# A change to a kernel

A Trainium2 kernel in raw Bass. Each change is traced through the code before it is run; then its result is given, and at the end why.

## The inputs

From the reference program:

~~~python
kernel_name = 'mk_early_fusion_embed_d2_tok_img768_r4_d2dcd6'
~~~

The reference program's inputs, by name, type and shape:

~~~text
x: float32 [2, 3, 64, 64]
x_txt: int32 [2, 512]
itok_BS_0_15: int32 [2, 512]
itok_BS_0_3: int32 [2, 512]
itok_BS_0_9999: int32 [2, 512]
itok_BS_0_2047: int32 [2, 512]
fside_BS_age_tau: float32 [2, 512]
fside_BS_delays_tau: float32 [2, 512]
L0_tok_W0: float32 [64, 48]
L0_tok_b0: float32 [64]
L0_tok_W1: float32 [64, 192]
L0_tok_b1: float32 [64]
L0_tok_W2: float32 [64, 768]
L0_tok_b2: float32 [64]
L0_tok_Wf: float32 [192, 192]
L0_tok_bf: float32 [192]
L0_tok_idx0: int32 [4096]
L0_tok_idx1: int32 [1024]
L0_tok_idx2: int32 [256]
L0_txt_word_table: float32 [8000, 192]
L0_txt_modalities_table: float32 [16, 192]
L0_txt_seg_table: float32 [4, 192]
L0_txt_npi_table: float32 [2500, 192]
L0_txt_posi_table: float32 [512, 192]
L0_txt_age_w: float32 [1, 191]
L0_txt_age_b: float32 [191]
L0_txt_age_w0: float32 [1, 1]
L0_txt_age_b0: float32 [1]
L0_txt_delay_w: float32 [1, 191]
L0_txt_delay_b: float32 [191]
L0_txt_delay_w0: float32 [1, 1]
L0_txt_delay_b0: float32 [1]
L0_txt_ln_gamma: float32 [192]
L0_txt_ln_beta: float32 [192]
L0_attn_W_in: float32 [192, 902]
L0_attn_conv_w: float32 [512, 4]
L0_attn_conv_b: float32 [512]
L0_attn_dt_bias: float32 [6]
L0_attn_A_log: float32 [6]
L0_attn_D: float32 [6]
L0_attn_norm_w: float32 [384]
L0_attn_W_out: float32 [384, 192]
L0_ffn_Wr: float32 [8, 192]
L0_ffn_W1: float32 [8, 768, 192]
L0_ffn_b1: float32 [8, 768]
L0_ffn_W2: float32 [8, 192, 768]
L0_ffn_b2: float32 [8, 192]
L0_ffn_sW1: float32 [768, 192]
L0_ffn_sb1: float32 [768]
L0_ffn_sW2: float32 [192, 768]
L0_ffn_sb2: float32 [192]
L1_attn_w_qkv: float32 [192, 576]
L1_attn_b_qkv: float32 [576]
L1_attn_scale: float32 [12]
L1_attn_w_proj: float32 [192, 192]
L1_attn_b_proj: float32 [192]
L1_ffn_gate_weight: float32 [16, 192]
L1_ffn_Wg: float32 [16, 768, 192]
L1_ffn_Wu: float32 [16, 768, 192]
L1_ffn_Wd: float32 [16, 192, 768]
L1_ffn_Ws_g: float32 [384, 192]
L1_ffn_Ws_u: float32 [384, 192]
L1_ffn_Ws_d: float32 [192, 384]
~~~

## The kernel

This version passes the check below. Parts that the changes do not touch are left out, as marked.

~~~python
from contextlib import ExitStack
import numpy as np
import concourse.bass as bass
from concourse import mybir
F32 = mybir.dt.float32
BF16 = mybir.dt.bfloat16
I32 = mybir.dt.int32
U32 = mybir.dt.uint32
ACT = mybir.ActivationFunctionType
ALU = mybir.AluOpType
AX = mybir.AxisListType
P = 128
B = 2
D = 192
DT = D - P
IMG_TOK, TXT_TOK = 256, 512
S = IMG_TOK + TXT_TOK
T = B * S // P
TB = S // P
TI = IMG_TOK // P
CH = 512
NC = B * S // CH
GP, EMB = 16, 64
# ... lines 24 to 26 left out
WORD_V, MOD_V, SEG_V, NPI_V, POSI_V = 8000, 16, 4, 2500, 512
NTT = B * TXT_TOK // P
DI, DS, NH, HD = 384, 64, 6, 64
XBC = DI + 2 * DS
E0, H0 = 8, 768
M0 = H0 // P
AH, AD = 12, 16
AG = 3
HALF = S // 2
NEG = -1.0e30
E1, FE, FS = 16, 768, 384
CAP = 192
HC = CAP // 2
M1, MS = FE // P, FS // P
INV_2PI = float(np.float32(1.0 / (2.0 * np.pi)))
TWO_PI_HI = 6.28125
TWO_PI_LO = float(np.float32(2.0 * np.pi - 6.28125))
ROUND = 12582912.0
PI = float(np.nextafter(np.float32(np.pi), np.float32(0)))
def text_tile(j):
    return (j // (NTT // B)) * TB + TI + j % (NTT // B)
def build(nc, a, out):
    with ExitStack() as ctx:
        def sb(name, shape, dt=F32):
            return ctx.enter_context(nc.sbuf_tensor(name, shape, dt))
        def sem(name):
            return ctx.enter_context(nc.semaphore(name))
        def dram(name, shape):
            return nc.dram_tensor(name, shape, F32, kind="Internal").ap()
        ps = ctx.enter_context(nc.psum_tensor("ps", [P, 8, CH], F32))
        h = sb("h", [P, T, D])
        xn = sb("xn", [P, T, D])
        xT0 = sb("xT0", [P, B * S])
        xT1 = sb("xT1", [DT + 1, B * S])
# ... lines 61 to 65 left out
        ident = sb("ident", [P, P])
        identb = sb("identb", [P, P], BF16)
        negd = sb("negd", [P, P], BF16)
        negd0 = sb("negd0", [P, P], BF16)
        xn_rows = dram("xn_rows", [B * S, D])
        arena = sb("arena", [P, 13312])
        arena2 = sb("arena2", [P, 18432])
        def view(base, off, shape, rows=P):
            n = int(np.prod(shape))
            ap = base[0:rows, off:off + n]
            if len(shape) == 2:
                ap = ap.rearrange("p (a b) -> p a b", b=shape[1])
            elif len(shape) == 3:
                ap = ap.rearrange("p (a b c) -> p a b c", b=shape[1], c=shape[2])
            return ap
# ... lines 81 to 155 left out
        gtm = sb("gtm", [P, T, E0])
        iota8 = sb("iota8", [P, T, E0])
        gT = view(arena2, 0, [B * S], rows=E0 + 1)
        b2all = view(arena2, 1536, [D], rows=E0 + 1)
        qT = view(arena, 0, [AG, B * S])
        kT = view(arena, 4608, [AG, B * S])
        wq0 = view(arena2, 0, [3, 384])
        wq1 = view(arena2, 1152, [3, 384], rows=DT + 1)
        va = view(arena2, 2304, [T, 384])
        oT = view(arena2, 6912, [AG, B * S])
        pbuf = view(arena2, 11520, [3, S])
        wproj = view(arena2, 13824, [AG, D])
        mxw = view(arena2, 14400, [TB, P])
        bsel = view(arena2, 15168, [P])
        qscale = view(arena2, 15296, [AG])
        rec = view(arena2, 15300, [S])
        gw0 = sb("gw0", [P, E1])
        gw1 = sb("gw1", [DT, E1])
        sc = view(arena, 0, [B * S], rows=E1)
# ... lines 175 to 196 left out
        ld_qkv, ld_share = map(sem, "ld_qkv ld_share".split())
        ld_exp = [sem(f"ld_exp_{i}") for i in range(2)]
        consts, masks, vstep, vchain, achain, idx_ok = map(
            sem, "consts masks vstep vchain achain idx_ok".split())
# ... lines 201 to 213 left out
        lg_ps, lg_d, lg_e, gates_ok, gT_ps, gT_sb, b2_ps, up_ps, up_sb, dn_ps, h_moe = map(
            sem, "lg_ps lg_d lg_e gates_ok gT_ps gT_sb b2_ps up_ps up_sb dn_ps h_moe".split())
        pv_done = sem("pv_done")
        qkv_ps, qkv_sb, s_ps, s_max, m_T, q_aug, st_ps, p_sb, o_ps, o_sb, r_ps, o_n, pr_ps, h_att = map(
            sem, "qkv_ps qkv_sb s_ps s_max m_T q_aug st_ps p_sb o_ps o_sb r_ps o_n pr_ps h_att".split())
        sc_ps, sc_sb, topk, tk_ps, tk_sb, sh_ps, sh_g, sh_h, shd_ps, h_sh = map(
            sem, "sc_ps sc_sb topk tk_ps tk_sb sh_ps sh_g sh_h shd_ps h_sh".split())
        xn_out, base_out = sem("xn_out"), sem("base_out")
# ... lines 222 to 226 left out
        def _(sp):
            def load(dst, src, s):
                sp.dma_start(dst, src).then_inc(s, 16)
            def bcast(row, n):
                return row.partition_broadcast(n)
# ... lines 232 to 268 left out
            load(gw1[:], a["gwT"][P:D], ld_router)
            sp.wait_ge(h_txt, NTT)
            sp.wait_ge(t12_sb, 2)
            sp.wait_ge(y12_sb, 1)
            sp.wait_ge(h_img, 4)
            load(b2all, a["b2all"], ld_b2)
            for e in range(E0 + 1):
                if e >= 2:
                    sp.wait_ge(dn_ps, T * (e - 1))
                s = ld_up0[e % 2]
                load(upw0[:, e % 2], a["up0"][e, 0:P], s)
                load(upw1[:, e % 2], a["up0"][e, P:D + 1], s)
                load(dnw[:, e % 2].rearrange("p (k n) -> p k n", n=D),
                     a["down0"][e].rearrange("(k p) n -> p k n", p=P), s)
            sp.wait_ge(h_ssm, T)
            sp.wait_ge(h_moe, T)
            for k in range(3):
                load(wq0[:, k], a["w_qkv"][k, 0:P], ld_qkv)
                load(wq1[:, k], a["w_qkv"][k, P:D + 1], ld_qkv)
            load(wproj, a["w_proj"].rearrange("(g p) n -> p g n", p=P), ld_qkv)
            load(bsel, a["bsel"], ld_qkv)
            load(qscale, a["qscale"], ld_qkv)
            sp.wait_ge(o_sb, 2 * AG)
            for k in range(2):
                load(sgw0[:, k], a["shared_up"][k, 0:P], ld_share)
                load(sgw1[:, k], a["shared_up"][k, P:D], ld_share)
            load(sdw, a["shared_down"].rearrange("(k p) n -> p k n", p=P), ld_share)
            sp.wait_ge(ln_x[3], T)
            sp.dma_start(xn_rows.rearrange("(t p) d -> p t d", p=P), xn[:]).then_inc(xn_out, 16)
            def expert_weights(e):
                s = ld_exp[e % 2]
                for k in range(2):
                    load(ew0[:, e % 2, k * FE:(k + 1) * FE], a["expert_up"][e, k, 0:P], s)
                    load(ew1[:, e % 2, k * FE:(k + 1) * FE], a["expert_up"][e, k, P:D], s)
                load(edw[:, e % 2].rearrange("p (k n) -> p k n", n=D),
                     a["expert_down"][e].rearrange("(k p) n -> p k n", p=P), s)
            sp.wait_ge(pr_ps, T)
            expert_weights(0)
            expert_weights(1)
            sp.wait_ge(h_sh, T)
            sp.dma_start(out.rearrange("b (t p) d -> p (b t) d", p=P), h[:]).then_inc(base_out, 16)
            for e in range(2, E1):
                sp.wait_ge(ed_ps, e - 1)
                expert_weights(e)
            sp.wait_ge(xn_out, 16)
            sp.wait_ge(base_out, 16)
        @block.gpsimd
        def _(pool):
            g = nc.gpsimd
            g.memset(ident[:], 0.0).then_inc(consts, 1)
            g.memset(negd[:], 0.0).then_inc(consts, 1)
            g.memset(mhalf[:], -0.5).then_inc(consts, 1)
            g.iota(pcol[:], [[P, N1 // P]], base=0, channel_multiplier=1,
                   allow_small_or_imprecise_dtypes=True).then_inc(consts, 1)
            g.iota(iota8[:], [[0, T], [1, E0]], base=0, channel_multiplier=0,
                   allow_small_or_imprecise_dtypes=True).then_inc(consts, 1)
            pool.wait_ge(consts, 5)
            g.affine_select(out=ident[:], in_=ident[:], compare_op=ALU.not_equal, fill=1.0, base=0,
                            pattern=[[-1, P]], channel_multiplier=1).then_inc(consts, 1)
            g.affine_select(out=negd[:], in_=negd[:], compare_op=ALU.not_equal, fill=NEG, base=0,
                            pattern=[[-1, P]], channel_multiplier=1).then_inc(consts, 1)
            pool.wait_ge(idx_ok, 1)
            tabs = [a["word_table"], a["npi_table"], a["posi_table"]]
            for j in range(NTT):
# ... lines 333 to 337 left out
            for c in range(2 * GP):
# ... lines 339 to 342 left out
                ).then_inc(pix_in, 16)
            pool.wait_ge(emb_var, 1)
            g.tensor_tensor(rstd[:, 0:NTT], vare[:, 0:NTT], mhalf[:, 0:NTT], ALU.pow).then_inc(emb_rstd, 1)
            for k in range(4):
                pool.wait_ge(ln_var[k], 1)
                g.tensor_tensor(rstd[:], vare[:], mhalf[:], ALU.pow).then_inc(ln_rstd[k], 1)
                if k == 0:
                    for i in range(TB):
                        pool.wait_ge(ssm_var, i + 1)
                        g.tensor_tensor(srs[:], ssq[:], mhalf[:, 0:2], ALU.pow).then_inc(ssm_rs, 1)
            def gather(e):
                if e >= 2:
                    pool.wait_ge(x_T, e - 1)
                for k in range(2):
                    g.indirect_dma_start(
                        out=xg[:, e % 2, k * D:(k + 1) * D], out_offset=None, in_=xn_rows,
                        in_offset=bass.IndirectOffsetOnAxis(ap=slot_id[:, k, e:e + 1], axis=0),
                    ).then_inc(xg_in[e % 2], 16)
            pool.wait_ge(xn_out, 16)
            pool.wait_ge(tk_sb, 2)
            gather(0)
            gather(1)
            out_rows = out.rearrange("b s d -> (b s) d")
            pool.wait_ge(base_out, 16)
            for e in range(E1):
                pool.wait_ge(e_y, 2 * (e + 1))
                if e >= 1:
                    pool.wait_ge(added, 32 * e)
                for k in range(2):
                    g.indirect_dma_start(
# ... lines 373 to 375 left out
                if e + 2 < E1:
                    gather(e + 2)
            pool.wait_ge(added, 32 * E1)
        @block.vector
        def _(dve):
            v = nc.vector
            n = [0]
            def link(ins):
                n[0] += 1
                ins.then_inc(vchain, 1)
                dve.wait_ge(vchain, n[0])
            v.memset(xT1[DT:DT + 1, :], 1.0).then_inc(vstep, 1)
            v.memset(gates[:, :, E0:E0 + 1], 0.2)
            dve.wait_ge(ld_idx, 32)
# ... lines 390 to 397 left out
            link(v.tensor_scalar(msneg, msneg, 0.0, mscon[:, 1:2], ALU.max, ALU.min))
            v.tensor_scalar(ms1h, msneg, mscon[:, 2:3], None, ALU.is_equal).then_inc(ms_hot, 1)
            dve.wait_ge(ld_img, 16 * 15)
            for lo, hi, lim in ((0, N1, N1), (N1, N1 + N2, N2)):
# ... lines 402 to 519 left out
                def heads(x):
                    return x.rearrange("p (n d) -> p n d", d=HD)
                def per_head(k):
                    return coef[:, k].unsqueeze(2).to_broadcast([P, NH, HD])
# ... lines 524 to 545 left out
            v.tensor_copy(topf[:], topi[:, :, 0:2])
            v.tensor_tensor(gex[:], top[:, :, 1], top[:, :, 0], ALU.subtract).then_inc(lg_d, 1)
            dve.wait_ge(lg_e, 1)
            link(v.tensor_scalar(gate2[:, :, 1], gex[:], 1.0, None, ALU.add))
            link(v.reciprocal(gate2[:, :, 0], gate2[:, :, 1]))
            link(v.tensor_tensor(gate2[:, :, 1], gate2[:, :, 0], gex[:], ALU.mult))
            def wide(x):
                return x.unsqueeze(2).to_broadcast([P, T, E0])
# ... lines 554 to 556 left out
            link(v.tensor_tensor(gtm[:], gtm[:], wide(gate2[:, :, 1]), ALU.mult))
            v.tensor_tensor(gates[:, :, 0:E0], gates[:, :, 0:E0], gtm[:], ALU.add).then_inc(gates_ok, 1)
            for c in range(NC):
                dve.wait_ge(gT_ps, c + 1)
                v.tensor_copy(gT[:, c * CH:(c + 1) * CH], ps[0:E0 + 1, c, :]).then_inc(gT_sb, 1)
            for t in range(T):
                if t % 2 == 0:
                    dve.wait_ge(b2_ps, t + 2)
                link(v.tensor_tensor(h[:, t], h[:, t], ps[:, t // 2, (t % 2) * D:(t % 2 + 1) * D], ALU.add))
            v.memset(mxw, 0.0).then_inc(vstep, 1)
            for e in range(E0 + 1):
                for t in range(T):
                    u = e * T + t
# ... lines 570 to 572 left out
            layer_norm(2, h_moe, T * (E0 + 1))
            v.tensor_copy(identb[:], ident[:]).then_inc(masks, 1)
            v.tensor_copy(negd0[:], negd[:]).then_inc(masks, 1)
            dve.wait_ge(masks, 2)
            v.memset(negd0[0:1, 0:1], 0.0).then_inc(masks, 1)
            dve.wait_ge(ld_qkv, 9 * 16)
            for g in range(AG):
                for c in range(NC):
                    n0 = 2 * (g * NC + c)
                    dve.wait_ge(qkv_ps, n0 + 1)
                    v.tensor_scalar(qT[:, g, c * CH:(c + 1) * CH], ps[:, n0 % 8, :], qscale[:, g:g + 1], None,
                                    ALU.mult).then_inc(qkv_sb, 1)
                    dve.wait_ge(qkv_ps, n0 + 2)
                    v.tensor_copy(kT[:, g, c * CH:(c + 1) * CH], ps[:, (n0 + 1) % 8, :]).then_inc(qkv_sb, 1)
            for t in range(T):
                n0 = 2 * AG * NC + t
                dve.wait_ge(qkv_ps, n0 + 1)
                v.tensor_copy(va[:, t], ps[:, n0 % 8, 0:384]).then_inc(qkv_sb, 1)
            dve.wait_ge(vstep, 2)
            for G in range(B * AG):
                b, g = G // AG, G % AG
                if G >= 1:
                    dve.wait_ge(m_T, G)
                for qi in range(TB):
                    for s in range(4):
                        u = (G * TB + qi) * 4 + s
                        dve.wait_ge(s_ps, u + 1)
                        v.tensor_reduce(mxw[:, qi, 32 * s + AD:32 * s + AD + 1], ps[:, (0, 4)[u % 2]:(0, 4)[u % 2] + 2, 0:HALF],
                                        AX.XY, ALU.max, negate=True).then_inc(s_max, 1)
                dve.wait_ge(m_T, G + 1)
                cols = slice(b * S, (b + 1) * S)
                v.tensor_tensor(qT[:, g, cols].rearrange("p (a b) -> p a b", a=2), qT[:, g, cols].rearrange("p (a b) -> p a b", a=2),
                                ps[:, 6:8, 0:HALF], ALU.add).then_inc(q_aug, 1)
                dve.wait_ge(o_ps, G + 1)
                ov = oT[:, g, cols].rearrange("p (a b) -> p a b", a=2)
                v.tensor_copy(ov, ps[:, 2:4, 0:HALF]).then_inc(o_sb, 1)
                dve.wait_ge(r_ps, G + 1)
                link(v.reciprocal(rec.rearrange("p (a b) -> p a b", a=2), ps[:, 6:8, 0:HALF]))
                v.tensor_tensor(oT[:, g, cols], oT[:, g, cols], rec, ALU.mult).then_inc(o_n, 1)
            for t in range(T):
                dve.wait_ge(pr_ps, t + 1)
                v.tensor_tensor(h[:, t], h[:, t], ps[:, t % 4, 0:D], ALU.add).then_inc(h_att, 1)
            layer_norm(3, h_att, T)
            dve.wait_ge(sc_sb, NC)
            def top8(r):
                o = slice(8 * r, 8 * r + 8)
                link(v.max(tval[:, o], sc))
                link(v.max_index(tidx[:, o], tval[:, o], sc))
                link(v.match_replace(sc, tval[:, o], sc, -1.0))
            def shared_product(u):
                dve.wait_ge(sh_g, u + 1)
                m, c = u // NC, u % NC
                v.tensor_tensor(shT[:, m, c * CH:(c + 1) * CH], ssg[:, u % 2], ps[:, 2 * (u % 2) + 1, :],
                                ALU.mult).then_inc(sh_h, 1)
# ... lines 627 to 652 left out
        def _(act):
# ... lines 654 to 657 left out
            def transposed(k):
                for c in range(NC):
                    act.wait_ge(ln_T[k], c + 1)
                    sc_.copy(xT0[:, c * CH:(c + 1) * CH], ps[:, c, :]).then_inc(ln_sb[k], 1)
                    sc_.copy(xT1[0:DT, c * CH:(c + 1) * CH], ps[0:DT, 3 + c, :]).then_inc(ln_sb[k], 1)
# ... lines 663 to 666 left out
            sc_.activation(dta[:], dtv[:], ACT.Exp).then_inc(dt_done, 1)
            act.wait_ge(dt_done, 1)
            sc_.activation(dta[:], dta[:], ACT.Ln, bias=1.0).then_inc(dt_done, 1)
            act.wait_ge(dt_m, 2)
            sc_.activation(decay[:], decay[:], ACT.Exp).then_inc(dt_done, 1)
            for i in range(TB):
                if i >= 1:
                    act.wait_ge(ssm_y, i)
                for b in range(B):
                    act.wait_ge(ssm_ps, 2 * (B * i + b) + 1)
                    sc_.activation(xbc[:, b], ps[:, 2 * b, :], ACT.Silu).then_inc(ssm_act, 1)
                    act.wait_ge(ssm_ps, 2 * (B * i + b) + 2)
                    sc_.activation(sz[:, b], ps[:, 2 * b + 1, 0:DI], ACT.Silu).then_inc(ssm_act, 1)
                act.wait_ge(ssm_y, i + 1)
                if i >= 1:
                    act.wait_ge(ssm_rs, i)
                for b in range(B):
                    sc_.activation(junk, yy[:, b], ACT.Square, accum_out=ssq[:, b:b + 1]).then_inc(ssm_ssq, 1)
                    act.wait_ge(ssm_ssq, 2 * i + b + 1)
                act.wait_ge(ssm_T, i + 1)
                sc_.copy(yyT[:, 0:4].rearrange("p a b -> p (a b)"), ps[:, 4, :]).then_inc(ssm_Tsb, 1)
                sc_.copy(yyT[:, 4:6].rearrange("p a b -> p (a b)"), ps[:, 5, 0:2 * P]).then_inc(ssm_Tsb, 1)
            transposed(1)
            act.wait_ge(lg_d, 1)
            sc_.activation(gex[:], gex[:], ACT.Exp).then_inc(lg_e, 1)
            for e in range(E0 + 1):
                for c in range(NC):
                    u = e * NC + c
                    if u >= 2:
                        act.wait_ge(dn_ps, 4 * (u - 1))
                    for m in range(M0):
                        act.wait_ge(up_ps, u * M0 + m + 1)
                        sc_.activation(hT[:, u % 2, m * CH:(m + 1) * CH], ps[:, (u * M0 + m) % 6, :],
                                       ACT.Relu).then_inc(up_sb, 1)
            transposed(2)
            for G in range(B * AG):
                for kj in range(TB):
                    for s in range(4):
                        u = (G * TB + kj) * 4 + s
                        if u >= 3:
                            act.wait_ge(pv_done, u - 2)
                        act.wait_ge(st_ps, u + 1)
                        sc_.activation(pbuf[:, u % 3].rearrange("p (a b) -> p a b", a=2),
                                       ps[:, (0, 4)[u % 2]:(0, 4)[u % 2] + 2, 0:HALF], ACT.Exp).then_inc(p_sb, 1)
            transposed(3)
            for c in range(NC):
                act.wait_ge(sc_ps, c + 1)
                sc_.activation(sc[:, c * CH:(c + 1) * CH], ps[0:E1, 6 + c % 2, :], ACT.Sigmoid).then_inc(sc_sb, 1)
            for u in range(MS * NC):
                if u >= 2:
                    act.wait_ge(sh_h, u - 1)
                act.wait_ge(sh_ps, u + 1)
                sc_.activation(ssg[:, u % 2], ps[:, 2 * (u % 2), :], ACT.Silu).then_inc(sh_g, 1)
            for e in range(E1):
                act.wait_ge(x_T, e + 1)
                if e >= 2:
                    act.wait_ge(e_ps, 3 * (e - 1))
                sc_.copy(xgT0[:, e % 2], ps[:, 4 + e % 2, 0:CAP]).then_inc(x_Tsb, 1)
                sc_.copy(xgT1[:, e % 2], ps[0:DT, 4 + e % 2, CAP:2 * CAP]).then_inc(x_Tsb, 1)
                for m in range(M1 // 2):
                    u = e * (M1 // 2) + m
                    if u >= 2:
                        act.wait_ge(e_h, u - 1)
                    act.wait_ge(e_ps, u + 1)
                    sc_.activation(esg[:, u % 2].rearrange("p (a b) -> p a b", a=2),
                                   ps[:, 2 * (u % 2):2 * (u % 2) + 2, 0:CAP], ACT.Silu).then_inc(e_g, 1)
        @block.tensor
        def _(pe):
# ... lines 735 to 779 left out
            def transposed(k):
                for t in range(T):
                    pe.wait_ge(ln_x[k], t + 1)
                    w = slice((t % 4) * P, (t % 4 + 1) * P)
                    tr(ps[:, t // 4, w], xn[:, t, 0:P], ident[:])
                    last = tr(ps[0:DT, 3 + t // 4, w], xn[:, t, P:D], ident[:])
                    if t % 4 == 3:
                        last.then_inc(ln_T[k], 1)
                pe.wait_ge(ln_sb[k], 2 * NC)
# ... lines 789 to 833 left out
            for t in range(T):
                mm(ps[:, t // 2, (t % 2) * D:(t % 2 + 1) * D], gT[:, t * P:(t + 1) * P], b2all, start=True,
                   stop=True).then_inc(b2_ps, 1)
            pe.wait_ge(vstep, 2)
            def up(e, c):
                u = e * NC + c
                for m in range(M0):
                    n0 = u * M0 + m
                    if n0 >= 6:
                        pe.wait_ge(up_sb, n0 - 5)
                    w = slice(c * CH, (c + 1) * CH)
                    o = ps[:, n0 % 6, :]
                    mm(o, upw0[:, e % 2, m * P:(m + 1) * P], xT0[:, w], start=True, stop=False)
                    mm(o, upw1[:, e % 2, m * P:(m + 1) * P], xT1[:, w], start=False, stop=True).then_inc(up_ps, 1)
            def down(e, c):
                u = e * NC + c
                pe.wait_ge(up_sb, M0 * (u + 1))
                for q in range(4):
                    n0 = e * T + c * 4 + q
                    if n0 >= 2:
                        pe.wait_ge(h_moe, n0 - 1)
                    for m in range(M0):
                        last = mm(ps[:, 6 + n0 % 2, 0:D], hT[:, u % 2, m * CH + q * P:m * CH + (q + 1) * P],
                                  dnw[:, e % 2, m * D:(m + 1) * D], start=(m == 0), stop=(m == M0 - 1))
                    last.then_inc(dn_ps, 1)
# ... lines 859 to 865 left out
            down(*units[-1])
            transposed(2)
            pe.wait_ge(ld_qkv, 9 * 16)
            n0 = 0
            for g in range(AG):
                for c in range(NC):
                    w = slice(c * CH, (c + 1) * CH)
                    for k in range(2):
                        if n0 >= 8:
                            pe.wait_ge(qkv_sb, n0 - 7)
                        mm(ps[:, n0 % 8, :], wq0[:, k, g * P:(g + 1) * P], xT0[:, w], start=True, stop=False)
                        mm(ps[:, n0 % 8, :], wq1[:, k, g * P:(g + 1) * P], xT1[:, w], start=False, stop=True).then_inc(qkv_ps, 1)
                        n0 += 1
            for t in range(T):
                w = slice(t * P, (t + 1) * P)
                pe.wait_ge(qkv_sb, n0 - 7)
                mm(ps[:, n0 % 8, 0:384], xT0[:, w], wq0[:, 2], start=True, stop=False)
                mm(ps[:, n0 % 8, 0:384], xT1[:, w], wq1[:, 2], start=False, stop=True).then_inc(qkv_ps, 1)
                n0 += 1
            pe.wait_ge(qkv_sb, n0)
            pe.wait_ge(masks, 3)
            for G in range(B * AG):
                b, g = G // AG, G % AG
                base = b * S
                def scores(x, y, i, s, rows, bank):
                    r = slice(32 * s, 32 * s + rows)
                    for hf in range(2):
                        diag = i // 3 == hf
                        o = ps[:, bank + hf, 0:HALF]
                        last = mm(o, x[r, g, base + i * P:base + (i + 1) * P], y[r, g, base + hf * HALF:base + (hf + 1) * HALF],
                                  start=True, stop=not diag)
                        if diag:
                            o = ps[:, bank + hf, (i % 3) * P:(i % 3 + 1) * P]
                            last = mm(o, identb[:], (negd0 if i == 0 else negd)[:], start=False, stop=True)
                    return last
                for qi in range(TB):
                    for s in range(4):
                        u = (G * TB + qi) * 4 + s
                        if u % 24 < 2 and G >= 1:
                            pe.wait_ge(p_sb, 24 * G)
                        if u >= 2:
                            pe.wait_ge(s_max, u - 1)
                        scores(qT, kT, qi, s, AD, (0, 4)[u % 2]).then_inc(s_ps, 1)
                pe.wait_ge(s_max, 24 * (G + 1))
                if G >= 1:
                    pe.wait_ge(o_n, G)
                for qi in range(TB):
                    last = tr(ps[:, 6 + qi // 3, (qi % 3) * P:(qi % 3 + 1) * P], mxw[:, qi], ident[:])
                last.then_inc(m_T, 1)
                pe.wait_ge(q_aug, G + 1)
                def values(u):
                    kj, s = (u % 24) // 4, u % 4
                    head = 4 * g + s
                    pe.wait_ge(p_sb, u + 1)
                    for hf in range(2):
                        last = mm(ps[32 * s:32 * s + 32, 2 + hf, 0:HALF], va[:, b * TB + kj, 32 * head:32 * head + 32],
                                  pbuf[:, u % 3, hf * HALF:(hf + 1) * HALF], start=(kj == 0), stop=(kj == TB - 1),
                                  skip_group_check=True)
                    last.then_inc(pv_done, 1)
                for kj in range(TB):
                    for s in range(4):
                        u = (G * TB + kj) * 4 + s
                        if u >= 2:
                            pe.wait_ge(p_sb, u - 1)
                        scores(kT, qT, kj, s, AD + 1, (0, 4)[u % 2]).then_inc(st_ps, 1)
                        if u % 24 >= 1:
                            values(u - 1)
                values(24 * G + 23)
                pe.wait_ge(pv_done, 24 * (G + 1))
                nc.tensor.matmul(ps[:, 6, 0:P], ident[:], ident[:], start=True, stop=True).then_inc(o_ps, 1)
                pe.wait_ge(o_sb, G + 1)
                for hf in range(2):
                    last = mm(ps[:, 6 + hf, 0:HALF], bsel, oT[:, g, base + hf * HALF:base + (hf + 1) * HALF], start=True, stop=True)
                last.then_inc(r_ps, 1)
            pe.wait_ge(o_n, B * AG)
            for t in range(T):
                if t >= 4:
                    pe.wait_ge(h_att, t - 3)
                for g in range(AG):
                    last = mm(ps[:, t % 4, 0:D], oT[:, g, t * P:(t + 1) * P], wproj[:, g], start=(g == 0), stop=(g == AG - 1))
                last.then_inc(pr_ps, 1)
            transposed(3)
            for c in range(NC):
# ... lines 949 to 951 left out
                mm(ps[0:E1, 6 + c % 2, :], gw0[:], xT0[:, w], start=True, stop=False)
                mm(ps[0:E1, 6 + c % 2, :], gw1[:], xT1[0:DT, w], start=False, stop=True).then_inc(sc_ps, 1)
            pe.wait_ge(ld_share, 80)
            for u in range(MS * NC):
# ... lines 956 to 968 left out
            last.then_inc(tk_ps, 1)
            pe.wait_ge(sh_h, MS * NC)
            for t in range(T):
                if t >= 2:
# ... lines 973 to 980 left out
            def rows_T(e):
                pe.wait_ge(xg_in[e % 2], 32 * (e // 2 + 1))
                if e >= 2:
                    pe.wait_ge(x_Tsb, 2 * (e - 1))
                for k in range(2):
                    w = slice(k * HC, (k + 1) * HC)
                    tr(ps[:, 4 + e % 2, w], xg[:, e % 2, k * D:k * D + P], ident[0:HC, 0:HC])
                    last = tr(ps[0:DT, 4 + e % 2, CAP + k * HC:CAP + (k + 1) * HC], xg[:, e % 2, k * D + P:(k + 1) * D], ident[0:HC, 0:HC])
                last.then_inc(x_T, 1)
# ... lines 990 to 1014 left out
def _interp(length, n_out):
    pos = (np.arange(n_out, dtype=np.float32) + np.float32(0.5)) * np.float32(length / n_out) - np.float32(0.5)
    pos = np.clip(pos, 0.0, length - 1).astype(np.float32)
    i0 = np.floor(pos).astype(np.int32)
    i1 = np.minimum(i0 + 1, length - 1)
    w = (pos - i0).astype(np.float32)
    m = np.zeros((length, n_out), np.float32)
    for n in range(n_out):
        m[i0[n], n] += np.float32(1.0) - w[n]
        m[i1[n], n] += w[n]
    return m
def kernel(**inputs):
# ... lines 1027 to 1035 left out
    def patches(p, pad):
        hh = 64 // p
        t = x.reshape(B, 3, hh, p, hh, p).transpose(2, 4, 0, 3, 5, 1).reshape(hh * hh, B, p * p * 3)
        o = z((hh * hh, B, pad), f32)
        o[:, :, :p * p * 3] = t
        return o.reshape(hh * hh, B * pad)
# ... lines 1042 to 1051 left out
    def tiles(v):
        return v.reshape(NTT, P).T
# ... lines 1054 to 1056 left out
    arr["glim"] = _np.tile(lim, (P, 1))
# ... lines 1058 to 1088 left out
    bsel = z((P, P), f32)
# ... lines 1090 to 1100 left out
    for name, v in arr.items():
        v = _np.ascontiguousarray(v)
        data["in_" + name] = v
        aps[name] = nc.dram_tensor("in_" + name, v.shape, _mybir.dt.from_np(v.dtype), kind="ExternalInput").ap()
    out = nc.dram_tensor("out_0", (B, S, D), _mybir.dt.float32, kind="ExternalOutput").ap()
# ... lines 1106 to 1109 left out
~~~

## The check

Each version is built for the chip and then run in the instruction-level simulator with its race detector on. The run must end, and the outputs must be finite and agree with the reference within bounds. A version can fail by a data race, a semaphore race, a deadlock, NaN or inf, wrong values, a read of memory that it has not written, or a refusal by the build. The simulator fills memory that was never written with NaN and refuses most reads of bytes that still belong to an earlier tile.

## Change 1, to the kernel above

~~~diff
--- before.py
+++ after.py
@@ -33,6 +33,9 @@
 AH, AD = 12, 16
 AG = 3
 HALF = S // 2
+SLOTS = ((0, 0), (0, 1), (1, 0), (0, 2), (2, 0), (1, 1))
+SK = len(SLOTS) * AD
+NPB = 8
 NEG = -1.0e30
 E1, FE, FS = 16, 768, 384
 CAP = 192
@@ -157,18 +160,24 @@
         iota8 = sb("iota8", [P, T, E0])
         gT = view(arena2, 0, [B * S], rows=E0 + 1)
         b2all = view(arena2, 1536, [D], rows=E0 + 1)
-        qT = view(arena, 0, [AG, B * S])
-        kT = view(arena, 4608, [AG, B * S])
         wq0 = view(arena2, 0, [3, 384])
         wq1 = view(arena2, 1152, [3, 384], rows=DT + 1)
         va = view(arena2, 2304, [T, 384])
         oT = view(arena2, 6912, [AG, B * S])
-        pbuf = view(arena2, 11520, [3, S])
-        wproj = view(arena2, 13824, [AG, D])
-        mxw = view(arena2, 14400, [TB, P])
-        bsel = view(arena2, 15168, [P])
-        qscale = view(arena2, 15296, [AG])
-        rec = view(arena2, 15300, [S])
+        pbuf = view(arena2, 11520, [NPB, S])
+        rec = view(arena2, 17664, [S])
+        stackQ = arena[:, 0:4608].bitcast(BF16).rearrange("p (r s n) -> p r s n", r=3, s=4)
+        stackK = arena[:, 4608:9216].bitcast(BF16).rearrange("p (r s n) -> p r s n", r=3, s=4)
+        rest = view(arena, 9216, [2, HALF])
+        parts = arena[:, 9984:12288].bitcast(BF16).rearrange("p (r j n) -> p r j n", r=4, j=3)
+        wproj = view(arena, 12288, [AG, D])
+        bsel = view(arena, 12864, [P])
+        qscale = view(arena, 12992, [AG])
+        mxh = sb("mxh", [P, 24, 2])
+        mxv = sb("mxv", [P, 24])
+        mxr = sb("mxr", [P, 24])
+        mxp = sb("mxp", [P, 24, 4], BF16)
+        split_rows = nc.dram_tensor("split_rows", [B * AG, 2, 3, P, S], BF16, kind="Internal").ap()
         gw0 = sb("gw0", [P, E1])
         gw1 = sb("gw1", [DT, E1])
         sc = view(arena, 0, [B * S], rows=E1)
@@ -214,8 +223,11 @@
         lg_ps, lg_d, lg_e, gates_ok, gT_ps, gT_sb, b2_ps, up_ps, up_sb, dn_ps, h_moe = map(
             sem, "lg_ps lg_d lg_e gates_ok gT_ps gT_sb b2_ps up_ps up_sb dn_ps h_moe".split())
         pv_done = sem("pv_done")
-        qkv_ps, qkv_sb, s_ps, s_max, m_T, q_aug, st_ps, p_sb, o_ps, o_sb, r_ps, o_n, pr_ps, h_att = map(
-            sem, "qkv_ps qkv_sb s_ps s_max m_T q_aug st_ps p_sb o_ps o_sb r_ps o_n pr_ps h_att".split())
+        qkv_ps, qkv_sb, s_ps, s_max, m_T, m_sb, m_parts, st_ps, p_sb, o_sb, r_ps, r_used, o_n, pr_ps, h_att = map(
+            sem, "qkv_ps qkv_sb s_ps s_max m_T m_sb m_parts st_ps p_sb o_sb r_ps r_used o_n pr_ps h_att".split())
+        part1, part2, part3, ones_k = map(sem, "part1 part2 part3 ones_k".split())
+        split_out = [sem(f"split_out_{i}") for i in range(4)]
+        ld_stack = [sem(f"ld_stack_{i}") for i in range(3)]
         sc_ps, sc_sb, topk, tk_ps, tk_sb, sh_ps, sh_g, sh_h, shd_ps, h_sh = map(
             sem, "sc_ps sc_sb topk tk_ps tk_sb sh_ps sh_g sh_h shd_ps h_sh".split())
         xn_out, base_out = sem("xn_out"), sem("base_out")
@@ -288,7 +300,27 @@
             load(wproj, a["w_proj"].rearrange("(g p) n -> p g n", p=P), ld_qkv)
             load(bsel, a["bsel"], ld_qkv)
             load(qscale, a["qscale"], ld_qkv)
-            sp.wait_ge(o_sb, 2 * AG)
+            def store_split(G):
+                for n in range(4 * G, 4 * G + 4):
+                    sp.wait_ge(part3, n + 1)
+                    half, w = n // 2 % 2, n % 2
+                    sp.dma_start(split_rows[G, w].rearrange("j p n -> p j n")[:, :, half * HALF:(half + 1) * HALF],
+                                 parts[:, n % 4]).then_inc(split_out[n % 4], 16)
+            def load_stacks(G):
+                for k in range(4):
+                    sp.wait_ge(split_out[k], 16 * (G + 1))
+                if G >= 3:
+                    sp.wait_ge(st_ps, 24 * (G - 2))
+                for w, stack in enumerate((stackQ, stackK)):
+                    for k, pair in enumerate(SLOTS):
+                        load(stack[AD * k:AD * (k + 1), G % 3],
+                             split_rows[G, w, pair[w]].rearrange("(s r) n -> r s n", s=4)[0:AD], ld_stack[G % 3])
+            for G in range(B * AG):
+                store_split(G)
+                if G >= 1:
+                    load_stacks(G - 1)
+            load_stacks(B * AG - 1)
+            sp.wait_ge(st_ps, 24 * B * AG)
             for k in range(2):
                 load(sgw0[:, k], a["shared_up"][k, 0:P], ld_share)
                 load(sgw1[:, k], a["shared_up"][k, P:D], ld_share)
@@ -346,6 +378,15 @@
             for k in range(4):
                 pool.wait_ge(ln_var[k], 1)
                 g.tensor_tensor(rstd[:], vare[:], mhalf[:], ALU.pow).then_inc(ln_rstd[k], 1)
+                if k == 2:
+                    for n in range(4 * B * AG):
+                        pool.wait_ge(qkv_sb, n + 1 + TB * (n // 12))
+                        if n >= 4:
+                            pool.wait_ge(split_out[n % 4], 16 * (n // 4))
+                        g.tensor_copy(parts[:, n % 4, 1], rest[:, n % 2]).then_inc(part2, 1)
+                        pool.wait_ge(part2, n + 1)
+                        g.tensor_tensor(parts[:, n % 4, 2], rest[:, n % 2], parts[:, n % 4, 1],
+                                        ALU.subtract).then_inc(part3, 1)
                 if k == 0:
                     for i in range(TB):
                         pool.wait_ge(ssm_var, i + 1)
@@ -379,11 +420,11 @@
         @block.vector
         def _(dve):
             v = nc.vector
-            n = [0]
+            chained = [0]
             def link(ins):
-                n[0] += 1
+                chained[0] += 1
                 ins.then_inc(vchain, 1)
-                dve.wait_ge(vchain, n[0])
+                dve.wait_ge(vchain, chained[0])
             v.memset(xT1[DT:DT + 1, :], 1.0).then_inc(vstep, 1)
             v.memset(gates[:, :, E0:E0 + 1], 0.2)
             dve.wait_ge(ld_idx, 32)
@@ -563,7 +604,7 @@
                 if t % 2 == 0:
                     dve.wait_ge(b2_ps, t + 2)
                 link(v.tensor_tensor(h[:, t], h[:, t], ps[:, t // 2, (t % 2) * D:(t % 2 + 1) * D], ALU.add))
-            v.memset(mxw, 0.0).then_inc(vstep, 1)
+            v.memset(gtm[:], 0.0).then_inc(vstep, 1)
             for e in range(E0 + 1):
                 for t in range(T):
                     u = e * T + t
@@ -576,39 +617,55 @@
             dve.wait_ge(masks, 2)
             v.memset(negd0[0:1, 0:1], 0.0).then_inc(masks, 1)
             dve.wait_ge(ld_qkv, 9 * 16)
-            for g in range(AG):
-                for c in range(NC):
-                    n0 = 2 * (g * NC + c)
-                    dve.wait_ge(qkv_ps, n0 + 1)
-                    v.tensor_scalar(qT[:, g, c * CH:(c + 1) * CH], ps[:, n0 % 8, :], qscale[:, g:g + 1], None,
-                                    ALU.mult).then_inc(qkv_sb, 1)
-                    dve.wait_ge(qkv_ps, n0 + 2)
-                    v.tensor_copy(kT[:, g, c * CH:(c + 1) * CH], ps[:, (n0 + 1) % 8, :]).then_inc(qkv_sb, 1)
-            for t in range(T):
-                n0 = 2 * AG * NC + t
-                dve.wait_ge(qkv_ps, n0 + 1)
-                v.tensor_copy(va[:, t], ps[:, n0 % 8, 0:384]).then_inc(qkv_sb, 1)
-            dve.wait_ge(vstep, 2)
+            v.memset(stackK[SK:SK + 3], 1.0).then_inc(ones_k, 1)
+            item = 0
+            for b in range(B):
+                for n in range(12 * b, 12 * b + 12):
+                    dve.wait_ge(part1, n + 1)
+                    if n >= 2:
+                        dve.wait_ge(part3, n - 1)
+                    v.scalar_tensor_tensor(out=rest[:, n % 2], in0=ps[:, item % 8, 0:HALF],
+                                           scalar=(1.0 if n % 2 else qscale[:, n // 4 % AG:n // 4 % AG + 1]),
+                                           in1=parts[:, n % 4, 0], op0=ALU.mult, op1=ALU.subtract).then_inc(qkv_sb, 1)
+                    item += 1
+                for t in range(b * TB, (b + 1) * TB):
+                    dve.wait_ge(qkv_ps, item + 1)
+                    v.tensor_copy(va[:, t], ps[:, item % 8, 0:384]).then_inc(qkv_sb, 1)
+                    item += 1
+            def maxima(G):
+                if G >= 1:
+                    dve.wait_ge(m_T, 4 * G)
+                for w in range(48 * G, 48 * (G + 1)):
+                    dve.wait_ge(s_ps, w + 1)
+                    v.tensor_reduce(mxh[:, w // 2 % 24, w % 2:w % 2 + 1], ps[:, 6 + w % 2, 0:HALF],
+                                    AX.X, ALU.max).then_inc(s_max, 1)
+                dve.wait_ge(s_max, 48 * (G + 1))
+                link(v.tensor_tensor(mxv[:], mxh[:, :, 0], mxh[:, :, 1], ALU.max))
+                link(v.tensor_scalar(mxp[:, :, 0], mxv[:], -1.0, None, ALU.mult))
+                link(v.scalar_tensor_tensor(out=mxr[:], in0=mxv[:], scalar=-1.0, in1=mxp[:, :, 0],
+                                            op0=ALU.mult, op1=ALU.subtract))
+                link(v.tensor_copy(mxp[:, :, 1], mxr[:]))
+                v.tensor_tensor(mxp[:, :, 2], mxr[:], mxp[:, :, 1], ALU.subtract).then_inc(m_parts, 1)
+            def max_rows(G):
+                for s in range(4):
+                    dve.wait_ge(m_T, 4 * G + s + 1)
+                    v.tensor_copy(stackQ[SK:SK + 3, G % 3, s], ps[SK:SK + 3, 6 + s % 2].bitcast(BF16)[:, 0:S]).then_inc(m_sb, 1)
+            def normalise(G):
+                w = oT[:, G % AG, (G // AG) * S:(G // AG + 1) * S]
+                dve.wait_ge(r_ps, G + 1)
+                if G >= 1:
+                    dve.wait_ge(o_n, G)
+                v.reciprocal(rec.rearrange("p (a b) -> p a b", a=2), ps[:, 6:8, 0:HALF]).then_inc(r_used, 1)
+                dve.wait_ge(r_used, G + 1)
+                v.tensor_tensor(w, w, rec, ALU.mult).then_inc(o_n, 1)
+            maxima(0)
             for G in range(B * AG):
-                b, g = G // AG, G % AG
+                max_rows(G)
                 if G >= 1:
-                    dve.wait_ge(m_T, G)
-                for qi in range(TB):
-                    for s in range(4):
-                        u = (G * TB + qi) * 4 + s
-                        dve.wait_ge(s_ps, u + 1)
-                        v.tensor_reduce(mxw[:, qi, 32 * s + AD:32 * s + AD + 1], ps[:, (0, 4)[u % 2]:(0, 4)[u % 2] + 2, 0:HALF],
-                                        AX.XY, ALU.max, negate=True).then_inc(s_max, 1)
-                dve.wait_ge(m_T, G + 1)
-                cols = slice(b * S, (b + 1) * S)
-                v.tensor_tensor(qT[:, g, cols].rearrange("p (a b) -> p a b", a=2), qT[:, g, cols].rearrange("p (a b) -> p a b", a=2),
-                                ps[:, 6:8, 0:HALF], ALU.add).then_inc(q_aug, 1)
-                dve.wait_ge(o_ps, G + 1)
-                ov = oT[:, g, cols].rearrange("p (a b) -> p a b", a=2)
-                v.tensor_copy(ov, ps[:, 2:4, 0:HALF]).then_inc(o_sb, 1)
-                dve.wait_ge(r_ps, G + 1)
-                link(v.reciprocal(rec.rearrange("p (a b) -> p a b", a=2), ps[:, 6:8, 0:HALF]))
-                v.tensor_tensor(oT[:, g, cols], oT[:, g, cols], rec, ALU.mult).then_inc(o_n, 1)
+                    normalise(G - 1)
+                if G + 1 < B * AG:
+                    maxima(G + 1)
+            normalise(B * AG - 1)
             for t in range(T):
                 dve.wait_ge(pr_ps, t + 1)
                 v.tensor_tensor(h[:, t], h[:, t], ps[:, t % 4, 0:D], ALU.add).then_inc(h_att, 1)
@@ -699,15 +756,26 @@
                         sc_.activation(hT[:, u % 2, m * CH:(m + 1) * CH], ps[:, (u * M0 + m) % 6, :],
                                        ACT.Relu).then_inc(up_sb, 1)
             transposed(2)
+            act.wait_ge(ld_qkv, 9 * 16)
+            for b in range(B):
+                for n in range(12 * b, 12 * b + 12):
+                    item = n + TB * b
+                    act.wait_ge(qkv_ps, item + 1)
+                    if n >= 4:
+                        act.wait_ge(split_out[n % 4], 16 * (n // 4))
+                    sc_.activation(parts[:, n % 4, 0], ps[:, item % 8, 0:HALF], ACT.Copy,
+                                   scale=(1.0 if n % 2 else qscale[:, n // 4 % AG:n // 4 % AG + 1])).then_inc(part1, 1)
             for G in range(B * AG):
-                for kj in range(TB):
-                    for s in range(4):
-                        u = (G * TB + kj) * 4 + s
-                        if u >= 3:
-                            act.wait_ge(pv_done, u - 2)
-                        act.wait_ge(st_ps, u + 1)
-                        sc_.activation(pbuf[:, u % 3].rearrange("p (a b) -> p a b", a=2),
-                                       ps[:, (0, 4)[u % 2]:(0, 4)[u % 2] + 2, 0:HALF], ACT.Exp).then_inc(p_sb, 1)
+                for u in range(24 * G, 24 * (G + 1)):
+                    if u >= NPB:
+                        act.wait_ge(pv_done, (u - NPB) // 4 + 1)
+                    act.wait_ge(st_ps, u + 1)
+                    bank = 2 + 2 * (u % 2)
+                    sc_.activation(pbuf[:, u % NPB].rearrange("p (a b) -> p a b", a=2),
+                                   ps[:, bank:bank + 2, 0:HALF], ACT.Exp).then_inc(p_sb, 1)
+                act.wait_ge(pv_done, TB * (G + 1))
+                sc_.copy(oT[:, G % AG, (G // AG) * S:(G // AG + 1) * S].rearrange("p (a b) -> p a b", a=2),
+                         ps[:, 0:2, 0:HALF]).then_inc(o_sb, 1)
             transposed(3)
             for c in range(NC):
                 act.wait_ge(sc_ps, c + 1)
@@ -866,77 +934,97 @@
             down(*units[-1])
             transposed(2)
             pe.wait_ge(ld_qkv, 9 * 16)
-            n0 = 0
-            for g in range(AG):
-                for c in range(NC):
-                    w = slice(c * CH, (c + 1) * CH)
-                    for k in range(2):
-                        if n0 >= 8:
-                            pe.wait_ge(qkv_sb, n0 - 7)
-                        mm(ps[:, n0 % 8, :], wq0[:, k, g * P:(g + 1) * P], xT0[:, w], start=True, stop=False)
-                        mm(ps[:, n0 % 8, :], wq1[:, k, g * P:(g + 1) * P], xT1[:, w], start=False, stop=True).then_inc(qkv_ps, 1)
-                        n0 += 1
-            for t in range(T):
-                w = slice(t * P, (t + 1) * P)
-                pe.wait_ge(qkv_sb, n0 - 7)
-                mm(ps[:, n0 % 8, 0:384], xT0[:, w], wq0[:, 2], start=True, stop=False)
-                mm(ps[:, n0 % 8, 0:384], xT1[:, w], wq1[:, 2], start=False, stop=True).then_inc(qkv_ps, 1)
-                n0 += 1
-            pe.wait_ge(qkv_sb, n0)
+            item = 0
+            for b in range(B):
+                for n in range(12 * b, 12 * b + 18):
+                    if item >= 8:
+                        pe.wait_ge(qkv_sb, item - 7)
+                    if n < 12 * b + 12:
+                        g, half, k = n // 4 % AG, n // 2 % 2, n % 2
+                        w = slice(b * S + half * HALF, b * S + (half + 1) * HALF)
+                        o = ps[:, item % 8, 0:HALF]
+                        mm(o, wq0[:, k, g * P:(g + 1) * P], xT0[:, w], start=True, stop=False)
+                        mm(o, wq1[:, k, g * P:(g + 1) * P], xT1[:, w], start=False, stop=True).then_inc(qkv_ps, 1)
+                    else:
+                        t = b * TB + n - 12 * b - 12
+                        w = slice(t * P, (t + 1) * P)
+                        o = ps[:, item % 8, 0:384]
+                        mm(o, xT0[:, w], wq0[:, 2], start=True, stop=False)
+                        mm(o, xT1[:, w], wq1[:, 2], start=False, stop=True).then_inc(qkv_ps, 1)
+                    item += 1
+            pe.wait_ge(qkv_sb, item)
             pe.wait_ge(masks, 3)
+            pe.wait_ge(ones_k, 1)
+            def scores(x, y, G, i, s, half, rows, o):
+                diag = i // 3 == half
+                last = mm(o, x[0:rows, G % 3, s, i * P:(i + 1) * P], y[0:rows, G % 3, s, half * HALF:(half + 1) * HALF],
+                          start=True, stop=not diag)
+                if diag:
+                    last = mm(o[:, (i % 3) * P:(i % 3 + 1) * P], identb[:], (negd0 if i == 0 else negd)[:],
+                              start=False, stop=True)
+                return last
+            def row_scores(G, n):
+                for half in range(2):
+                    w = (G * 24 + n) * 2 + half
+                    if w >= 2:
+                        pe.wait_ge(s_max, w - 1)
+                    scores(stackQ, stackK, G, n // 4, n % 4, half, SK, ps[:, 6 + half, 0:HALF]).then_inc(s_ps, 1)
+            def column_scores(G, n):
+                u = G * 24 + n
+                if u >= 2:
+                    pe.wait_ge(p_sb, u - 1)
+                bank = 2 + 2 * (u % 2)
+                for half in range(2):
+                    last = scores(stackK, stackQ, G, n // 4, n % 4, half, SK + 3, ps[:, bank + half, 0:HALF])
+                last.then_inc(st_ps, 1)
+            def values(G, kj):
+                b, g = G // AG, G % AG
+                pe.wait_ge(p_sb, G * 24 + 4 * kj + 4)
+                if kj == 0 and G >= 1:
+                    pe.wait_ge(o_sb, G)
+                for half in range(2):
+                    for s in range(4):
+                        u, head = G * 24 + 4 * kj + s, 4 * g + s
+                        last = mm(ps[32 * s:32 * s + 32, half, 0:HALF], va[:, b * TB + kj, 32 * head:32 * head + 32],
+                                  pbuf[:, u % NPB, half * HALF:(half + 1) * HALF], start=(kj == 0), stop=(kj == TB - 1),
+                                  skip_group_check=True)
+                last.then_inc(pv_done, 1)
+            def sums(G):
+                pe.wait_ge(o_sb, G + 1)
+                if G >= 1:
+                    pe.wait_ge(r_used, G)
+                w = (G // AG) * S
+                for half in range(2):
+                    last = mm(ps[:, 6 + half, 0:HALF], bsel, oT[:, G % AG, w + half * HALF:w + (half + 1) * HALF],
+                              start=True, stop=True)
+                last.then_inc(r_ps, 1)
+            pe.wait_ge(ld_stack[0], 12 * 16)
+            for n in range(24):
+                row_scores(0, n)
             for G in range(B * AG):
-                b, g = G // AG, G % AG
-                base = b * S
-                def scores(x, y, i, s, rows, bank):
-                    r = slice(32 * s, 32 * s + rows)
-                    for hf in range(2):
-                        diag = i // 3 == hf
-                        o = ps[:, bank + hf, 0:HALF]
-                        last = mm(o, x[r, g, base + i * P:base + (i + 1) * P], y[r, g, base + hf * HALF:base + (hf + 1) * HALF],
-                                  start=True, stop=not diag)
-                        if diag:
-                            o = ps[:, bank + hf, (i % 3) * P:(i % 3 + 1) * P]
-                            last = mm(o, identb[:], (negd0 if i == 0 else negd)[:], start=False, stop=True)
-                    return last
-                for qi in range(TB):
-                    for s in range(4):
-                        u = (G * TB + qi) * 4 + s
-                        if u % 24 < 2 and G >= 1:
-                            pe.wait_ge(p_sb, 24 * G)
-                        if u >= 2:
-                            pe.wait_ge(s_max, u - 1)
-                        scores(qT, kT, qi, s, AD, (0, 4)[u % 2]).then_inc(s_ps, 1)
-                pe.wait_ge(s_max, 24 * (G + 1))
+                pe.wait_ge(m_parts, G + 1)
+                for s in range(4):
+                    if s >= 2:
+                        pe.wait_ge(m_sb, 4 * G + s - 1)
+                    for qi in range(TB):
+                        last = tr(ps[SK:SK + 3, 6 + s % 2].bitcast(BF16)[:, qi * P:(qi + 1) * P],
+                                  mxp[:, 4 * qi + s, 0:3], identb[:])
+                    last.then_inc(m_T, 1)
+                pe.wait_ge(m_sb, 4 * G + 4)
                 if G >= 1:
-                    pe.wait_ge(o_n, G)
-                for qi in range(TB):
-                    last = tr(ps[:, 6 + qi // 3, (qi % 3) * P:(qi % 3 + 1) * P], mxw[:, qi], ident[:])
-                last.then_inc(m_T, 1)
-                pe.wait_ge(q_aug, G + 1)
-                def values(u):
-                    kj, s = (u % 24) // 4, u % 4
-                    head = 4 * g + s
-                    pe.wait_ge(p_sb, u + 1)
-                    for hf in range(2):
-                        last = mm(ps[32 * s:32 * s + 32, 2 + hf, 0:HALF], va[:, b * TB + kj, 32 * head:32 * head + 32],
-                                  pbuf[:, u % 3, hf * HALF:(hf + 1) * HALF], start=(kj == 0), stop=(kj == TB - 1),
-                                  skip_group_check=True)
-                    last.then_inc(pv_done, 1)
-                for kj in range(TB):
-                    for s in range(4):
-                        u = (G * TB + kj) * 4 + s
-                        if u >= 2:
-                            pe.wait_ge(p_sb, u - 1)
-                        scores(kT, qT, kj, s, AD + 1, (0, 4)[u % 2]).then_inc(st_ps, 1)
-                        if u % 24 >= 1:
-                            values(u - 1)
-                values(24 * G + 23)
-                pe.wait_ge(pv_done, 24 * (G + 1))
-                nc.tensor.matmul(ps[:, 6, 0:P], ident[:], ident[:], start=True, stop=True).then_inc(o_ps, 1)
-                pe.wait_ge(o_sb, G + 1)
-                for hf in range(2):
-                    last = mm(ps[:, 6 + hf, 0:HALF], bsel, oT[:, g, base + hf * HALF:base + (hf + 1) * HALF], start=True, stop=True)
-                last.then_inc(r_ps, 1)
+                    sums(G - 1)
+                for n in range(24):
+                    column_scores(G, n)
+                    if G + 1 < B * AG:
+                        if n == 0:
+                            pe.wait_ge(ld_stack[(G + 1) % 3], 12 * 16 * ((G + 1) // 3 + 1))
+                            if G >= 1:
+                                pe.wait_ge(r_used, G)
+                        row_scores(G + 1, n)
+                    if n % 4 == 3 and n >= 7:
+                        values(G, n // 4 - 1)
+                values(G, TB - 1)
+            sums(B * AG - 1)
             pe.wait_ge(o_n, B * AG)
             for t in range(T):
                 if t >= 4:
~~~

### Trace

1. The diff, in order.
- Constants: `SLOTS` has six pairs, `SK = len(SLOTS) * AD` = 6·16 = 96, `NPB` = 8.
- Views: `qT` and `kT` go. `stackQ`, `stackK`, `rest`, `parts`, `wproj`, `bsel`, `qscale` lie in `arena`; `pbuf` (8 slots) and `rec` in `arena2`. New are `mxh`, `mxv`, `mxr`, `mxp` and DRAM `split_rows`.
- Semaphores: `q_aug` and `o_ps` go; `m_sb`, `m_parts`, `r_used`, `part1..3`, `ones_k`, `split_out[4]`, `ld_stack[3]` come.
- SP: `store_split`, `load_stacks`, and a `st_ps` wait before the shared weights.
- Pool: second and third bf16 parts for 24 items.
- DVE: `chained` counter, `memset(gtm)`, a memset on `stackK[SK:SK + 3]`, `rest`, `va`, maxima, max rows, normalisation.
- ACT: part 0, exponentials into banks' readers 2 to 5, copy of `oT` from banks 0 and 1.
- PE: 36 projection items, stacked scores, grouped values, transposes of `mxp` to `ps[SK:SK + 3, 6 + s % 2]`.

2. Do the views fit? `stackQ`: 4608 fp32 words are 9216 bf16 = 3·4·768. `stackK` is the same and ends at 9216. `rest` ends at 9216+768 = 9984. `parts` holds 2304 words = 4608 bf16 = 4·3·384 and ends at 12288. `wproj` ends at 12864, `bsel` at 12992, `qscale` at 12995, under 13312. `pbuf` ends at 11520+8·768 = 17664 and `rec` at 18432, exactly the end of `arena2`. The new small tiles add 192+96+96+192 = 576 bytes per partition; the full total cannot be formed.

3. Could the loads of `wproj` into `arena` overwrite a live MoE buffer? Of `h_moe` SP waits only for `T` before them, while MoE goes on to 108. The places of `upw0`, `dnw` and `hT` are on left-out lines, so this stays undecided.

4. Projection counts. Each `b` has 12 `rest` items and 6 `va` items, so `qkv_sb` ends at 36. Pool's `n + 1 + TB * (n // 12)` gives 1 at n=0, 12 at n=11, 19 at n=12 and 30 at n=23, each the count just after that `rest`. PE item 8 waits for 1 before reusing bank 0; item 35 waits for 28, which frees bank 3. ACT reads the bank first and DVE waits `part1`, so the two readers of one bank are ordered. These counts agree.

5. Do the staging slots collide? ACT at n=4 waits `split_out[0]` ≥ 16 before writing `parts[:, 0, 0]`; at n=23 it waits `split_out[3]` ≥ 80, the store of n=19. DVE at n=2 waits `part3` ≥ 1 before rewriting `rest[:, 0]`. Pool waits `part2` before its subtraction reads part 1. The store of slot n%4 follows `part3` n+1. Each slot has one semaphore and one store in flight.

6. Does SP block itself? Its order is store 0, store 1, load 0, up to store 4, load 3, and load 3 waits `st_ps` ≥ 24. PE reaches columns of group 0 only after 36 items. Item n=23 needs `split_out[3]` ≥ 80, and store 4 (n=16..19) has been issued by then. DVE at n=23 needs `part3` ≥ 22, whose Pool item 21 needs `split_out[1]` ≥ 80, the store of n=17, also in store 4. PE therefore advances with loads 0, 1 and 2, and `st_ps` can reach 24. No cycle arises there.

7. Stack reuse. Load 3 fills slot 0 after 24 column scores of group 0, which end the last reads of that slot by PE in program order; the Trainium skill states that matmuls start and complete in program order. Twelve loads give 192, and PE waits 192 at groups 0..2 and 384 at 3..5. The loads write rows 0..95, while rows 96..98 come from `memset(stackK[SK:SK + 3])` and `max_rows`.

8. PSUM banks 6 and 7. `row_scores` waits `s_max` two halves back; `m_parts` follows all 48 maxima of the group; transposes at s=2 wait `m_sb` 4G+1; `sums` follows `m_sb` 4G+4; the next row scores wait `r_used` G. Banks 2 to 5 are paced by `p_sb` u-1. Banks 0 and 1 are restarted only after `o_sb` G. `pbuf` at u=8 waits `pv_done` 1, meaning values of u=0..3. The last, u=143, waits (143-8)//4+1 = 34, covering units up to 135. These orders hold.

9. Are the new operands legal where they start? For G=0, s=0, qi=0 the output is `ps[SK:SK + 3, 6 + s % 2].bitcast(BF16)[:, qi * P:(qi + 1) * P]`, that is partitions 96..98 of bank 6. The input `mxp[:, 0, 0:3]` is [128, 3] bf16 and `identb` is [128, 128] bf16, so the shape [3, 128] is right, and 768 bf16 take 1536 bytes, within one bank. The 2-byte transpose writes unit-step even runs, which is also sound.

10. The start partition is another matter. The Trainium skill's TensorE page says the output's PSUM start partition determines the column tile, at 0, 32, 64 or 96, and that the compiler refuses a tile position that differs. Row 96 is 64+32, the last of these. The output comes from three columns. Each pass of every group issues this form.

11. Could the instruction be covered by a helper? `tr` is on a left-out line, yet it is handed an AP that already starts at 96. The old outputs began at 0 or `32 * s`, with s = 0..3; the old `mxw` put its data in column 32·s+16 and transposed all 128 columns, so its output began at 0. The printed uses that begin elsewhere, such as `DT` = 64, are multiples of 32 as well.

12. The same row is used by DVE: `v.memset(stackK[SK:SK + 3], 1.0)` and `v.tensor_copy(stackQ[SK:SK + 3, G % 3, s], ps[SK:SK + 3, ...])`. The Trainium skill does not give a VectorE start-partition rule that settles these. DMA writes at 16, 32 and so on are another matter, since they name SBUF rows through DMA ports. The score matmuls read rows 0..95 or 0..98, which start at 0, and are not affected.

13. Remaining places. PE still waits `vstep` 2, now supplied by `memset(gtm[:], 0.0)`. `mxp` column 3 is never read. `rec` is rewritten only after `o_n` G. ACT's `qscale` reads follow `ld_qkv` at 144. Nothing here would be met before an operand fault.

14. Weighing: the transpose output at partition 96 is certain on every schedule and is met when the kernel is built. The possible overlap in step 3 comes later and is unseen. The forecast is a refusal by the build over the start partition of the `SK` rows.

Verdict before the run: the build refuses it (chance of passing: 7 in 100).

### Result

The version passed the check.

## Why change 1 passed

A near version failed with a data race:

~~~text
PsumBankConflict: PSUM bank conflict (core 0): PE WRITE(ps) and the earlier DVE READ(ps) both use PSUM bank 6, partitions 0-31, and nothing orders them: the earlier instruction is DVE instruction #973 and engine PE is only synchronized with DVE instructions through #972.
Prior Instruction I-2742 : DVE Reciprocal wait:S[r_ps]>=5 out=[dt.float32@arena2_set+17664:[[18432, 128], [1, 768]]] in=[dt.float32@ps_set+3072:[[4096, 128], [512, 2], [1, 384]]]  update:S[r_used]++1
[cut]
~~~

From that version to this one:

~~~diff
--- before.py
+++ after.py
@@ -654,4 +654,6 @@
                 w = oT[:, G % AG, (G // AG) * S:(G // AG + 1) * S]
                 dve.wait_ge(r_ps, G + 1)
+                if G >= 1:
+                    dve.wait_ge(o_n, G)
                 v.reciprocal(rec.rearrange("p (a b) -> p a b", a=2), ps[:, 6:8, 0:HALF]).then_inc(r_used, 1)
                 dve.wait_ge(r_used, G + 1)
@@ -990,4 +992,6 @@
             def sums(G):
                 pe.wait_ge(o_sb, G + 1)
+                if G >= 1:
+                    pe.wait_ge(r_used, G)
                 w = (G // AG) * S
                 for half in range(2):
~~~

The easiest place to break is the last `sums` call, where banks 6 and 7 are rewritten. `v.reciprocal(...)` in `normalise(G)` reads both banks and raises `r_used` to G+1. For groups 1 to 4, PE's program already holds `pe.wait_ge(r_used, G)` before `row_scores(G + 1, n)`, which also covers the later `sums(G)`. In iteration G=5 there are no next row scores, so only the wait inside `sums` protects: `sums(B * AG - 1)` waits `r_used` 5.

The near version lacks that line. Its message names the reciprocal waiting `S[r_ps]>=5`, which is `normalise(4)`, and a PE write of bank 6. The write is likely the first matmul of `sums(5)`. PE synchronised only through #972, likely the last `m_sb` copy of group 5, which stands just before that reciprocal. `o_sb` 6 comes from ACT's copy and orders nothing against the reciprocal.

The message states the rule, and the Trainium skill's PSUM page agrees: two engines must not use one bank and quadrant unordered. The `o_n` hunk guards `rec`, a different overlap. The message does not show that one, and its failure alone is not run.

The trace in hindsight. The forecast over the `SK` rows went wrong. It took the start of `ps[SK:SK + 3, 6 + s % 2]` as refused, yet `SK` is 6·16 = 96, and the Trainium skill lists 0, 32, 64 and 96 for tile positions. That page reports neuron-cc's refusal of a mismatched tile position. It was assumed, without any printed check, that this build refuses the start of the `SK` rows. The build accepted the transposes, and the DVE accesses at 96 that step 12 left open. The operand fault of step 13 and the forecast of step 14 rest on that assumption and fall with it. The simulator pass does not settle a chip run, which is not run.

Step 8 was incomplete. It closed banks 6 and 7 with "`sums` follows `m_sb` 4G+4" and the next row scores, and did not try G=5, where `if G + 1 < B * AG` skips those scores. `pe.wait_ge(r_used, G)` in `sums` closes it. Step 13's `rec` claim is right and rests on `dve.wait_ge(o_n, G)`. The overlap left undecided in step 3 drew no report in the passing run.

To carry over. When a pipelined PSUM bank is guarded by a wait inside a conditional next-group branch, trace the last group, where that branch is skipped, and find the wait that orders the final write after the other engine's read.
